# A change to a kernel

A Trainium2 kernel in raw Bass. Each change is traced through the code before it is run; then its result is given, and at the end why.

## The inputs

From the reference program:

~~~python
kernel_name = 'mk_gnn_preln_d2_gnn_r8_53ac95'
~~~

The reference program's inputs, by name, type and shape:

~~~text
x: float32 [6250, 256]
src: int32 [206250]
dst: int32 [206250]
edge_attr_64: float32 [206250, 64]
L0_gnn_W1: float32 [320, 512]
L0_gnn_b1: float32 [512]
L0_gnn_W2: float32 [512, 256]
L0_gnn_b2: float32 [256]
L1_gnn_w_neigh: float32 [256, 256]
L1_gnn_w_self: float32 [256, 256]
L1_gnn_b_self: float32 [256]
~~~

## The kernel

This version passes the check below. Parts that the changes do not touch are left out, as marked.

~~~python
from contextlib import ExitStack
import numpy as np
import concourse.bass as bass
from concourse import mybir
from concourse.alu_op_type import AluOpType as ALU
ACT = mybir.ActivationFunctionType
AX = mybir.AxisListType
F32 = mybir.dt.float32
F16 = mybir.dt.float16
BF16 = mybir.dt.bfloat16
I32 = mybir.dt.int32
U32 = mybir.dt.uint32
P = 128
def gnn_kernel(nc, x, src, dst, edges, w1, b1, w2, b2, wneighT, wselfT, bself, out):
    N, D = x.shape
    E, FE = edges.shape
    HID = w1.shape[1]
    DH = D // P
    HB = HID // P
    CH = 8
    GE = CH * P
    G = -(-E // GE)
    GF = G - 1
    REPEATED = GF * GE - (E - GE)
    G0 = min(G, P)
    G1 = G - G0
    T = 2 * (-(-N // (2 * P)))
    NP = T * P
    TF = N // P
    REST = N - TF * P
    TN = TF + 1
    U = T // 2
    WIN = 48
    NW = -(-N // WIN)
    SLOTS = 6
    PARTS = 3
    FULL = G // SLOTS
    TAIL = G - FULL * SLOTS
    LAG = PARTS - 1
    H0 = 7, 7 + U
    XL = 8
    XPARTS = TF // XL
    SPAN = 3
    BODIES = (FULL - H0[0]) // SPAN
    REMAIN = G - (H0[0] + BODIES * SPAN) * SLOTS
    BESIDE = BODIES
    NEED = -(-4 * P // (SPAN * SLOTS))
    LIMIT = NEED, 4 * P - NEED * SLOTS * H0[0]
    NM = 2 * P
    SL = P
    CB = NP // 2 // P
    CT = P // 2
    KEYS = 2 * TN
    SC = 8
    ST = CT // SC
    BC = SC // 2
    KB = 7
    GB = 4
    DB = CB - GB
    DT = 2 * DB
    GT = TN - DT
    NK = DB // KB
    CYCLE = 6
    GW = 32
    GC = 10
    GR = 2 * (P // GW) * GC
    GHALF = GC * (P // GW) // 2
    BURSTS = 2 * GT
    KEY0 = U // 2 - 3
    NOKEY = 1024.0
    SCALE = 2048.0
    EPS = 1e-5
    assert 0 < TAIL < SLOTS and G1 < P and FULL > H0[1] and U % SPAN == 1 and U % 2 == 1
    assert TF % XL == 0 and XPARTS < H0[0] and FE == 64 and NP >= N + WIN and 2 * P >= NEED * LAG
    assert DT == CYCLE * GT and T == TN + 1 and DB % KB == 0 and CB == U and BC * KEYS <= 512
    assert KEY0 == BESIDE + 1 and NK == 3 and E < 2 ** 24 and GR <= P and GB * GR <= 512
    ctx = ExitStack()
    with ctx:
        def sb(name, shape, dt):
            return ctx.enter_context(nc.sbuf_tensor(name, shape, dt))
        def sem(name):
            return ctx.enter_context(nc.semaphore(name))
        def sems(name, n=2):
            return [sem(f"{name}{q}") for q in range(n)]
        table = nc.dram_tensor("h1_table", (NP, 2 * D), F16).ap()
        xr = sb("xr", [P, T, D], F32)
        hreg = sb("hreg", [P, T, D], F32)
        h0T = hreg[:, :, :].rearrange("p t (h n) -> p t h n", h=DH)
        htab = hreg[:, :, :].rearrange("p t d -> p (t d)").bitcast(F16).rearrange("p (t d) -> p t d", t=T)
        sumT = hreg[:, :, :].rearrange("p t d -> p (t d)").rearrange("p (h n) -> p h n", h=DH)
        areg = sb("areg", [P, NP], F32)
        acc = areg
        adj = areg[:, :].bitcast(BF16)[:, 0:2 * P * TN].rearrange("p (q n h) -> p q n h", q=2, n=P)
        rs1 = sb("rs1", [P, T], F32)
        nm1 = sb("nm1", [P, T], F32)
        cntN = sb("cntN", [P, T], F32)
        invT = sb("invT", [P, T], F32)
        wide = sb("wide", [P, 5 * HID + 2 * GB * SL + max(G * CH, GHALF * D - 5 * HID - 2 * GB * SL, 2 * KB * SL)], F32)
        relT = wide[:, 5 * HID + 2 * GB * SL:5 * HID + 2 * GB * SL + G * CH].rearrange("p (g c) -> p g c", c=CH)
        base = sb("base", [1, G], I32)
# ... lines 101 to 108 left out
        gidxf = wide[:, 5 * HID:5 * HID + 2 * GB * SL].rearrange("p (k b s) -> p k b s", k=2, b=GB)
        near = wide[:, 0:GHALF * D].bitcast(F16).rearrange("p (k d) -> p k d", d=2 * D)
        wns = sb("wns", [P, DH, D], F32)
        wss = sb("wss", [P, DH, D], F32)
# ... lines 113 to 165 left out
        neigh16 = more[:, :, :].rearrange("p a s -> p (a s)")
        onenear = neigh16[:, 0:GHALF * GW].rearrange("p (k w) -> p k w", w=GW)
        nearkey = neigh16[:, KB * SL:KB * SL + GB * GR]
        nearsrc = aggn[:, :, :].rearrange("p q n -> p (q n)").bitcast(U32)[:, 0:GB * GR]
# ... lines 170 to 191 left out
        cpl = [ctx.enter_context(nc.psum_tensor(f"couples{n}", [P, 2, 512], F32)) for n in range(2)]
        bank = [cpl[0][:, 0, :], cpl[0][:, 1, :], cpl[1][:, 0, :], cpl[1][:, 1, :]]
        bank16 = bank[1].bitcast(F16)
        bank += [ctx.enter_context(nc.psum_tensor(f"bank{n}", [P, 512], F32))[:, :] for n in range(4, 8)]
        s_raw = sem("s_raw")
        s_base = sem("s_base")
        s_x = sems("s_x_", XPARTS)
        s_w = sem("s_w")
        s_zero = sem("s_zero")
# ... lines 201 to 213 left out
        s_b2 = sem("s_b2")
        s_edges = sems("s_edges_", SLOTS)
        s_oneh = sems("s_oneh_", SLOTS)
        s_esum = sems("s_esum_", SLOTS)
        s_added = sems("s_added_", SLOTS)
        s_acc = sem("s_acc")
        s_cntp = sem("s_cntp")
        s_cnt = sem("s_cnt")
        s_cntT = sem("s_cntT")
        s_totb = sem("s_totb")
        s_startp = sem("s_startp")
        s_start = sem("s_start")
        s_places = sem("s_places")
        s_keys = sem("s_keys")
        s_keytr = sem("s_keytr")
        s_lotr = sem("s_lotr")
        s_keyT = sem("s_keyT")
        s_loT = sem("s_loT")
        s_nopl = sem("s_nopl")
        s_noplp = sem("s_noplp")
        s_flag1 = sem("s_flag1")
        s_agg = sems("s_agg_")
        s_hidp = sems("s_hidp_")
        s_hids = sems("s_hids_")
        s_outp = sems("s_outp_")
        s_x1 = sems("s_x1_")
        s_var1 = sems("s_var1_")
        s_sd1 = sems("s_sd1_")
        s_ln1 = sems("s_ln1_")
        s_hi = sems("s_hi_")
        s_tab = sems("s_tab_")
        s_one = sem("s_one")
        s_cplp = sem("s_cplp")
        s_adj = sem("s_adj")
        s_dense = sem("s_dense")
        s_sumN = sem("s_sumN")
        s_h1 = sem("s_h1")
        s_near = sem("s_near")
        s_nearin = sem("s_nearin")
        s_neartr = sem("s_neartr")
        s_nearsrc = sem("s_nearsrc")
        s_rows = sem("s_rows")
        s_onenear = sem("s_onenear")
        s_burst = sem("s_burst")
        s_trp = sem("s_trp")
        s_trs = sem("s_trs")
        s_outq = sem("s_outq")
        s_res = sem("s_res")
        s_out = sems("s_out_", 3)
        a_tr = sem("a_tr")
        a_trc = sem("a_trc")
        a_edges = sem("a_edges")
        a_oneh = sem("a_oneh")
        a_sum = sem("a_sum")
        a_group = sem("a_group")
        n_raw = sem("n_raw")
        n_rawf = sem("n_rawf")
        n_tr = sem("n_tr")
        n_trc = sem("n_trc")
        n_table = sem("n_table")
        n_h = sem("n_h")
        n_hT = sem("n_hT")
        n_hTs = sem("n_hTs")
        n_selfp = sem("n_selfp")
        n_self = sem("n_self")
        n_stage = sem("n_stage")
        n_rows = sem("n_rows")
        n_oneb = sem("n_oneb")
        n_sum = sem("n_sum")
        n_group = sem("n_group")
        n_done = sem("n_done")
        n_sumc = sem("n_sumc")
        n_neighp = sem("n_neighp")
        n_res = sem("n_res")
        n_out = sem("n_out")
        def edge_rows(g):
            return edges[bass.ds(g * GE, GE), :].rearrange("(p c) f -> p (c f)", c=CH)
        last_edge_rows = edges[E - GE:E, :].rearrange("(p c) f -> p (c f)", c=CH)
        def in_windows(eng):
            eng.wait_ge(s_flag, 1)
            return eng.value_load(flag[0:1, 0:1], min_val=0, max_val=1) < 1
        def in_places(eng):
            eng.wait_ge(s_flag1, 1)
            return eng.value_load(flag[0:1, 1:2], min_val=0, max_val=1) < 1
        def later(i):
            return not isinstance(i, int) or i > 0
        def group_at(k, j):
            return H0[0] + SPAN * k + j // SLOTS, j % SLOTS
        def loop(eng, body, first, end, step=1):
            with eng.Fori(first, end, step) as i:
                body(i)
        def load_index_table(sp, into, done, v):
            sp.dma_start(into[0:G0, 0, :], v[0:G0 * GE].rearrange("(g j) -> g j", g=G0)).then_inc(done, 16)
            sp.dma_start(into[0:G1 - 1, 1, :], v[G0 * GE:GF * GE].rearrange("(g j) -> g j", g=G1 - 1)).then_inc(done, 16)
            sp.dma_start(into[G1 - 1:G1, 1, :], v[E - GE:E].rearrange("(g j) -> g j", g=1)).then_inc(done, 16)
        def transpose_table(pe, into, tab, c):
            for b, m in ((0, G0), (1, G1)):
                ins = pe.transpose(into[:, b * P:b * P + m],
                                   tab[0:m, b, :].rearrange("g (p c) -> g c p", c=CH)[:, c, :], ident[0:m, 0:m])
            return ins
        def mask_repeated(pool, v):
            return pool.affine_select(out=v, in_=v, compare_op=ALU.is_ge, fill=-NOKEY * 8, base=-REPEATED,
                                      pattern=[[1, CH]] + [[0, 2]] * (len(v.shape) - 2), channel_multiplier=CH)
        def tile_pairs(v, g):
            return v[:, bass.ds(g, 1), :, :].rearrange("p a c d -> p (a c) d")
        def tile_of(v, t):
            return v[:, bass.ds(t, 1), :].rearrange("p a d -> p (a d)")
        block = ctx.enter_context(nc.Block())
        @block.sync
        def _(sp):
            load_index_table(sp, rawi, s_raw, dst)
            def load(i, q, rows_of=None):
                if later(i):
                    sp.wait_ge(s_esum[q], i)
                sp.dma_start(edg[:, q, :, :].rearrange("p c f -> p (c f)"),
                             edge_rows(SLOTS * i + q) if rows_of is None else rows_of).then_inc(s_edges[q], 16)
            for q in range(SLOTS):
                load(0, q)
            with nc.allow_non_contiguous_dma(reason="one index of each group"):
                sp.dma_start(base[0:1, 0:GF], dst[0:GF * GE].rearrange("(g j) -> j g", g=GF)[0:1, :]).then_inc(s_base, 16)
            sp.dma_start(base[0:1, GF:G], dst[E - GE:E - GE + 1].rearrange("(a b) -> a b", a=1)).then_inc(s_base, 16)
            def load_x(part):
                t = part * XL
                sp.dma_start(xr[:, t:t + XL, :],
                             x[t * P:(t + XL) * P, :].rearrange("(t p) d -> p t d", p=P)).then_inc(s_x[part], 16)
                if part == XPARTS - 1:
                    sp.dma_start(xr[0:REST, TF, :], x[TF * P:N, :]).then_inc(s_x[part], 16)
            def load_weights():
                sp.dma_start(b2bc[:, :], b2.rearrange("(a n) -> a n", a=1).broadcast_to([P, D])).then_inc(s_w, 16)
                sp.dma_start(bsbc[:, :], bself.rearrange("(a n) -> a n", a=1).broadcast_to([P, D])).then_inc(s_w, 16)
                sp.dma_start(w1a[0:FE, :], w1[0:FE, :]).then_inc(s_w, 16)
                sp.dma_start(w1b[:, :, :], w1[FE:FE + D, :].rearrange("(h p) n -> p h n", p=P)).then_inc(s_w, 16)
                sp.dma_start(w2s[:, :, :], w2.rearrange("(h p) n -> p h n", p=P)).then_inc(s_w, 16)
                sp.dma_start(wns[:, :, :], wneighT.rearrange("(h p) n -> p h n", p=P)).then_inc(s_w, 16)
                sp.dma_start(wss[:, :, :], wselfT.rearrange("(h p) n -> p h n", p=P)).then_inc(s_w, 16)
                with nc.allow_non_contiguous_dma(reason="a bias on the partitions"):
                    sp.dma_start(b1T[:, :], b1.rearrange("(h p) -> p h", p=P)).then_inc(s_w, 16)
            sp.wait_ge(s_zero, 2)
            load_x(0)
            with sp.If(in_windows(sp)):
                def load_slots(i):
                    for q in range(SLOTS):
                        load(i, q)
# ... lines 357 to 369 left out
                def load_any(g, rows_of=None):
                    sp.wait_ge(a_group, g)
                    sp.dma_start(edg[:, 0, :, :].rearrange("p c f -> p (c f)"),
                                 edge_rows(g) if rows_of is None else rows_of).then_inc(a_edges, 16)
                loop(sp, load_any, 1, GF)
                load_any(GF, last_edge_rows)
            def store_h1(i, q):
                u = 2 * i + q
                sp.wait_ge(s_tab[q], i + 1)
                sp.dma_start(table[bass.ds(2 * u * P, 2 * P), :].rearrange("(t p) d -> p t d", p=P),
                             htab[:, bass.ds(2 * u, 2), :]).then_inc(n_table, 16)
            def store_two(i):
                store_h1(i, 0)
                store_h1(i, 1)
            loop(sp, store_two, 0, U // 2)
            store_h1(U // 2, 0)
            with sp.If(in_places(sp)):
                def result(t, m, q, n=P):
                    sp.wait_ge(s_res, m + 1)
                    sp.dma_start(out[bass.ds(t * P, n), :], finished[q][0:n, :]).then_inc(s_out[q], 16)
                def cycle(i, last=False):
                    for c in range(CYCLE):
                        result(CYCLE * i + c, (CYCLE + 1) * i + c, c % 2)
                    result(DT + i, (CYCLE + 1) * i + CYCLE, 2, REST if last else P)
                loop(sp, cycle, 0, GT - 1)
                cycle(GT - 1, last=True)
                sp.wait_ge(s_out[0], 16 * (DT // 2))
                sp.wait_ge(s_out[1], 16 * (DT // 2))
                sp.wait_ge(s_out[2], 16 * GT)
            with sp.Else():
                sp.wait_ge(s_adj, ST)
                load_index_table(sp, raw1i[:, 0], n_raw, dst)
                load_index_table(sp, raw1i[:, 1], n_raw, src)
                def any_result(t, n=P):
                    sp.wait_ge(n_res, t + 1)
                    sp.dma_start(out[bass.ds(t * P, n), :], hbuf[0:n, 0, 0, :]).then_inc(n_out, 16)
# ... lines 406 to 409 left out
        def _(pool):
# ... lines 411 to 431 left out
            pool.affine_select(out=ident[:, :], in_=ident[:, :], compare_op=ALU.not_equal, fill=1.0,
                               base=0, pattern=[[-1, P]], channel_multiplier=1)
            pool.drain()
            pool.tensor_copy(ident16[:, :], ident[:, :])
            for k in range(2):
                pool.affine_select(out=below[:, k, :], in_=below[:, k, :], compare_op=ALU.is_ge, fill=1.0,
                                   base=k * P, pattern=[[-2, P]], channel_multiplier=1)
                pool.affine_select(out=below_windows[:, k, :].rearrange("p (t c w) -> p t c w", t=2, c=GC),
                                   in_=below_windows[:, k, :].rearrange("p (t c w) -> p t c w", t=2, c=GC),
                                   compare_op=ALU.is_ge, fill=1.0, base=k * P, pattern=[[-P, 2], [0, GC], [-GW, P // GW]],
                                   channel_multiplier=1)
            pool.affine_select(out=tiles_before[:, :], in_=tiles_before[:, :], compare_op=ALU.is_ge, fill=1.0,
                               base=0, pattern=[[-2, CB]], channel_multiplier=1).then_inc(s_const, 1)
            pool.memset(acc[:, :], 0.0).then_inc(s_const, 1)
            pool.memset(aggn[:, :, :], 0.0)
            pool.wait_ge(s_idx_act, CH)
            mask_repeated(pool, relP[:, GF, :, :]).then_inc(s_masked, 1)
            def add_b2(u):
                pool.wait_ge(s_h0, 2 * u + 2)
                v = xr[:, bass.ds(2 * u, 2), :]
                pool.tensor_tensor(v, v, b2bc[:, :].unsqueeze(1).broadcast_to([P, 2, D]), ALU.add).then_inc(s_b2, 1)
            with pool.If(in_windows(pool)):
                pool.wait_ge(s_w, 8 * 16)
                loop(pool, add_b2, 0, U)
            with pool.Else():
                pool.wait_ge(a_trc, CH)
                mask_repeated(pool, dstT0[:, GF, :]).then_inc(s_masked, 1)
                pool.wait_ge(s_w, 8 * 16)
                loop(pool, add_b2, 0, U)
            pool.wait_ge(s_start, 1)
            for b in range(DB):
                for k, v in enumerate((dst, src)):
                    pool.indirect_dma_start(kreg[:, k, b, :], None, v.rearrange("(e a) -> e a", a=1),
                                            bass.IndirectOffsetOnAxis(ap=startu[:, b:b + 1], axis=0)).then_inc(s_places, 16)
                if b % KB == KB - 1:
                    pool.wait_ge(s_places, 16 * 2 * (b + 1))
            for b in range(GB):
                for k, v in enumerate((dst, src)):
                    pool.indirect_dma_start(gidx[0:GR, k, b, :], None, v.rearrange("(e a) -> e a", a=1),
                                            bass.IndirectOffsetOnAxis(ap=gstart[:, b:b + 1], axis=0)).then_inc(s_near, 16)
            with pool.If(in_places(pool)):
                pool.wait_ge(n_table, 16 * U)
                pool.wait_ge(s_nearsrc, 1)
                for n in range(BURSTS):
                    if n > 0:
                        pool.wait_ge(s_burst, n)
                    for k in range(GHALF):
                        pool.wait_ge(s_cplp, min((CYCLE // 2 * n + 1) * ST + k, DT * ST))
                        pool.indirect_dma_start(near[:, k, :], None, table,
                                                bass.IndirectOffsetOnAxis(ap=nearsrc[:, n * GHALF + k:n * GHALF + k + 1],
                                                                          axis=0)).then_inc(s_rows, 16)
            with pool.Else():
                pool.wait_ge(n_trc, 2 * CH)
                mask_repeated(pool, dstT1[:, GF, :]).then_inc(s_masked, 2)
                def any_group(n):
                    pool.wait_ge(n_table, 16 * U)
                    pool.wait_ge(n_stage, n)
                    for c in range(CH):
                        pool.indirect_dma_start(rows[:, c, :], None, table,
                                                bass.IndirectOffsetOnAxis(ap=stage[:, c:c + 1], axis=0)).then_inc(n_rows, 16)
                loop(pool, any_group, 1, G + 1)
        @block.scalar
        def _(act):
            for c in range(CH):
                act.wait_ge(s_idx_tr, c + 1)
                act.activation(relP[:, :, c, :], bank[c % 2][:, 0:G].unsqueeze(2).broadcast_to([P, G, 2]),
                               ACT.Copy).then_inc(s_idx_act, 1)
            unused = hids[:, :, :, :].rearrange("p q b n -> p (q b) n")
            def passes(part):
                lo, hi = part * XL, (part + 1) * XL if part < XPARTS - 1 else T
                act.wait_ge(s_x[part], 32 if part == XPARTS - 1 else 16)
                for t in range(lo, hi):
                    if t % 8 == 0:
                        act.drain()
                    act.activation(unused[:, t % 8, :], xr[:, t, :], ACT.Copy, accum_out=ln0[:, 0, t:t + 1])
                act.drain()
                act.activation(ln0[:, 1, lo:hi], ln0[:, 0, lo:hi], ACT.Copy, scale=-1.0 / D)
                act.drain()
                for t in range(lo, hi):
                    if t % 8 == 0 and t > lo:
                        act.drain()
                    act.activation(unused[:, t % 8, :], xr[:, t, :], ACT.Square, bias=ln0[:, 1, t:t + 1], scale=1.0,
                                   accum_out=ln0[:, 2, t:t + 1])
# ... lines 515 to 519 left out
            def hidden(i, q, own=0):
                if later(i):
                    act.wait_ge(s_outp[q], i)
                for k in range(2):
                    act.wait_ge(s_hidp[q], 2 * i + k + 1)
                    for b in range(2):
                        ins = act.activation(hids[:, q, 2 * k + b, :], bank[4 + k - 2 * q * own][:, b * NM:(b + 1) * NM],
                                             ACT.Relu, bias=b1T[:, 2 * k + b:2 * k + b + 1])
                    ins.then_inc(s_hids[q], 1)
            def sd_of(i, q):
                act.wait_ge(s_var1[q], i + 1)
                act.activation(sd[:, q, :], ve[:, q, :], ACT.Sqrt).then_inc(s_sd1[q], 1)
            def h1(i, q):
                u = 2 * i + q
                act.wait_ge(s_ln1[q], i + 1)
                act.activation(rs1[:, bass.ds(2 * u, 2)], rsq[:, q, :], ACT.Copy)
                act.activation(nm1[:, bass.ds(2 * u, 2)], nmq[:, q, :], ACT.Copy)
                if later(i):
                    act.wait_ge(s_tab[q], i)
                for t in range(2):
                    act.activation(hbuf[:, q, t, :], tile_of(xr, 2 * u + t),
                                   ACT.Relu, bias=nmq[:, q, t:t + 1], scale=rsq[:, q, t:t + 1])
                act.drain()
                act.activation(htab[:, bass.ds(2 * u, 2), 0:D], hbuf[:, q, :, :], ACT.Copy).then_inc(s_hi[q], 1)
            def h0(u):
                if later(u):
                    act.wait_ge(s_h0tr, u)
                else:
                    act.wait_ge(s_ln0, 1)
                for t in range(2):
                    act.activation(h0buf[:, t, :], tile_of(xr, 2 * u + t), ACT.Relu, bias=ln0[:, 5, bass.ds(2 * u + t, 1)],
                                   scale=ln0[:, 4, bass.ds(2 * u + t, 1)]).then_inc(s_h0, 1)
            def copy_h0(u):
                act.wait_ge(s_h0tr, u + 1)
                act.activation(h0T[:, bass.ds(2 * u, 2), :, :],
                               bank[3].rearrange("p (t h n) -> p t h n", t=2, h=DH), ACT.Copy).then_inc(s_h0T, 1)
# ... lines 556 to 590 left out
                def both_h0(u):
                    h0(u)
                    copy_h0(u)
                both_h0(0)
                loop(act, both_h0, 1, U)
                def any_layer0(i):
                    hidden(i, 0)
                    hidden(i, 1)
                    for q in range(2):
                        sd_of(i, q)
                    for q in range(2):
                        h1(i, q)
                any_layer0(0)
                loop(act, any_layer0, 1, BESIDE)
            def copy_keys(n):
                act.wait_ge(s_keytr, n + 1)
                act.activation(pairs16[:, 0, bass.ds(n * KB * P, KB * P), :],
                               bank16[:, 0:KB * P].unsqueeze(2).broadcast_to([P, KB * P, 2]), ACT.Copy).then_inc(s_keyT, 1)
            def copy_places(n):
                act.wait_ge(s_lotr, n + 1)
                act.activation(pairs16[:, 1, bass.ds(n * KB * P, KB * P), :],
                               bank16[:, 0:KB * P].unsqueeze(2).broadcast_to([P, KB * P, 2]), ACT.Copy).then_inc(s_loT, 1)
            def layer0(i, n=None):
                hidden(i, 0)
                hidden(i, 1, own=1)
                if n is not None:
                    copy_keys(n)
                for q in range(2):
                    sd_of(i, q)
                for q in range(2):
                    h1(i, q)
                if n is not None:
                    copy_places(n)
# ... lines 624 to 631 left out
            def copy_counts(t, par, s):
                act.wait_ge(s_cplp, t * ST + s + 1)
                step = adj[:, par, :, :].rearrange("p n h -> p (n h)")[:, s * SC * KEYS:(s + 1) * SC * KEYS]
                act.activation(step.rearrange("p (a k) -> p a k", a=2),
                               cpl[s % 2][:, :, 0:BC * KEYS], ACT.Copy).then_inc(s_adj, 1)
            def h1_tile(t, m):
                if later(m):
                    act.wait_ge(s_trp, m)
                act.activation(h1buf[:, :], tile_of(xr, t), ACT.Relu,
                               bias=nm1[:, bass.ds(t, 1)], scale=rs1[:, bass.ds(t, 1)]).then_inc(s_h1, 1)
            def copy_transposed(m):
                act.wait_ge(s_trp, m + 1)
                if later(m):
                    act.wait_ge(s_outq, m)
                act.activation(bothT, bank[6][:, :], ACT.Copy).then_inc(s_trs, 1)
            for s in range(ST):
                copy_counts(0, 0, s)
            with act.If(in_places(act)):
                def tile(i, c, first=False, last=False):
                    t, m = CYCLE * i + c, (CYCLE + 1) * i + c - 1
                    if not first and not last:
                        act.wait_ge(s_dense, t)
                    for s in range(ST):
                        if not last:
                            copy_counts(t + 1, (c + 1) % 2, s)
                        if not first:
# ... lines 658 to 661 left out
                            if c == 0 and s == 4:
                                h1_tile(DT + i - 1, m)
                            if c == 0 and s == 5:
                                copy_transposed(m)
                tile(0, 0, first=True)
                for c in range(1, CYCLE):
                    tile(0, c)
                with act.Fori(1, GT - 1) as i:
                    for c in range(CYCLE):
                        tile(i, c)
                for c in range(CYCLE):
                    tile(GT - 1, c, last=(c == CYCLE - 1))
                m = (CYCLE + 1) * GT - 2
                h1_tile(DT - 1, m)
                copy_transposed(m)
                h1_tile(TN - 1, m + 1)
# ... lines 678 to 683 left out
                def self_part(t):
                    if later(t):
                        act.wait_ge(n_hT, t)
                    act.activation(hbuf[:, 0, 0, :], tile_of(xr, t), ACT.Relu,
                                   bias=nm1[:, bass.ds(t, 1)], scale=rs1[:, bass.ds(t, 1)]).then_inc(n_h, 1)
                    act.wait_ge(n_hT, t + 1)
                    if later(t):
                        act.wait_ge(n_selfp, t)
                    act.activation(hbuf[:, 0, 1, :], bank[4][:, 0:D], ACT.Copy).then_inc(n_hTs, 1)
                self_part(0)
                loop(act, self_part, 1, TN)
                def any_src(g):
                    if later(g):
                        act.wait_ge(n_group, g)
                    act.activation(stage[:, :], tile_of(srcT, g), ACT.Copy).then_inc(n_stage, 1)
# ... lines 699 to 701 left out
                def copy_sums(t):
                    if later(t):
                        act.wait_ge(n_neighp, t)
                    act.activation(hids[:, 0, 0, :].rearrange("p (h n) -> p h n", h=DH),
                                   sumT[:, :, bass.ds(t * P, P)], ACT.Copy).then_inc(n_sumc, 1)
# ... lines 707 to 709 left out
        def _(pe):
# ... lines 711 to 718 left out
            def h0tr(u):
                pe.wait_ge(s_h0, 2 * u + 2)
                if later(u):
                    pe.wait_ge(s_h0T, u)
                for t in range(2):
                    for h in range(DH):
                        ins = pe.transpose(bank[3][:, (t * DH + h) * P:(t * DH + h + 1) * P],
                                           h0buf[:, t, h * P:(h + 1) * P], ident[:, :])
                ins.then_inc(s_h0tr, 1)
            def edge_sums(into, q):
                k = q % PARTS
                for c in range(CH):
                    pe.matmul(into[0:FE, 0:WIN], edg[:, q, c, :], oneh[:, k, c, :], start=(c == 0), stop=(c == CH - 1))
                    ins = pe.matmul(into[FE:P, 0:WIN], ones_top, oneh_top[:, k, c, :], start=(c == 0),
                                    stop=(c == CH - 1))
                return ins
            def hidden(i, q, k, own=0):
                u = 2 * i + q
# ... lines 737 to 754 left out
            def outer(i, q, t):
                if t == 0:
                    if later(i):
                        pe.wait_ge(s_x1[q], i)
                    pe.wait_ge(s_hids[q], 2 * i + 2)
                for b in range(HB):
                    ins = pe.matmul(bank[6 + q][:, t * D:(t + 1) * D], hids[:, q, b, t * P:(t + 1) * P], w2s[:, b, :],
                                    start=(b == 0), stop=(b == HB - 1))
                if t == 1:
                    ins.then_inc(s_outp[q], 1)
# ... lines 765 to 767 left out
                def group(i, q):
                    pe.wait_ge(s_edges[q], 16 * (i + 1))
                    pe.wait_ge(s_oneh[q], i + 1)
                    if q >= PARTS:
                        pe.wait_ge(s_added[q - PARTS], i + 1)
                    elif later(i):
                        pe.wait_ge(s_added[q - PARTS], i)
                    else:
                        pe.wait_ge(s_idx_act, CH)
                    edge_sums(bank[q % PARTS], q).then_inc(s_esum[q], 1)
                def groups(i):
                    for q in range(SLOTS):
                        group(i, q)
                def span(k, i=None, pairs=SPAN, size=SPAN * SLOTS):
                    for j in range(SPAN * SLOTS):
                        if j < size:
                            group(*group_at(k, j))
                        if i is not None and j in parts:
                            part, a, b = parts[j]
                            part(i, a, b)
                        if j % SLOTS == SLOTS - 1 and j // SLOTS < pairs:
                            h0tr(SPAN * k + j // SLOTS)
# ... lines 790 to 805 left out
                def any_group(g):
                    with pe.Fori(0, NW) as w:
                        if later(g):
                            pe.wait_ge(a_edges, 16 * g)
                        else:
                            pe.wait_ge(s_edges[0], 16)
                        pe.wait_ge(a_oneh, g * NW + w + 1)
                        edge_sums(bank[0], 0).then_inc(a_sum, 1)
# ... lines 814 to 816 left out
                def any_layer0(i):
                    for part, a, b in parts.values():
                        part(i, a, b)
# ... lines 820 to 836 left out
            def key_transposes(n, v, done):
                pe.wait_ge(s_keys, n + 1)
                if done is s_lotr:
                    pe.wait_ge(s_keyT, n + 1)
                elif later(n):
                    pe.wait_ge(s_loT, n)
                for j in range(KB):
                    ins = pe.transpose(bank16[:, j * P:(j + 1) * P], v[:, j * SL:(j + 1) * SL], ident16[:, :])
                ins.then_inc(done, 1)
            def layer0(i, n=None):
                for q in range(2):
                    for k in range(2):
                        hidden(i, q, k, own=1)
                if n is not None:
                    key_transposes(n, key16[n % 2], s_keytr)
                for q in range(2):
                    outer(i, q, 0)
                    outer(i, q, 1)
                if n is not None:
                    key_transposes(n, lo16[n % 2], s_lotr)
# ... lines 857 to 875 left out
            def couples(t, s):
                n = t * ST + s
                pe.wait_ge(s_one, n + 1)
                if isinstance(n, int) and n < 2:
                    pe.wait_ge(s_loT, NK)
                else:
                    pe.wait_ge(s_adj, n - 1)
                q = s % 2
                for c in range(SC):
                    ins = pe.matmul(cpl[q][:, c // BC, (c % BC) * KEYS:(c % BC + 1) * KEYS], onesrc[:, q, c, :],
                                    onekey[:, q, c, :], start=True, stop=True)
                ins.then_inc(s_cplp, 1)
            def dense(t, par, h0_, h1_):
                for h in range(h0_, h1_):
                    ins = pe.matmul(bank[4 + par], adj[:, par, :, h], htab[:, h, :], start=(h == 0), stop=(h == TN - 1))
                return ins
            def transposes(m):
                pe.wait_ge(s_sumN, m + 1)
                pe.wait_ge(s_h1, m + 1)
                if later(m):
                    pe.wait_ge(s_trs, m)
                for k, v in enumerate((sumN, h1buf)):
                    for h in range(DH):
                        ins = pe.transpose(bank[6][:, (2 * k + h) * P:(2 * k + h + 1) * P], v[:, h * P:(h + 1) * P], ident[:, :])
                ins.then_inc(s_trp, 1)
            def products(m, into):
                pe.wait_ge(s_trs, m + 1)
                for k, w in enumerate((wns, wss)):
                    for h in range(DH):
                        ins = pe.matmul(into[:, 0:D], bothT[:, (2 * k + h) * P:(2 * k + h + 1) * P], w[:, h, :],
                                        start=(k == 0 and h == 0), stop=(k == 1 and h == DH - 1))
                ins.then_inc(s_outq, 1)
            def near_sums(n, half, before):
                if before is not None:
                    pe.wait_ge(s_res, before)
                pe.wait_ge(s_rows, 16 * GHALF * (n + 1))
                pe.wait_ge(s_onenear, n + 1)
                for k in range(GHALF):
                    w = k % (P // GW)
                    ins = pe.matmul(bank[7][w * GW:(w + 1) * GW, :], onenear[:, k, :], near[:, k, :],
                                    start=(half == 0 and k < P // GW), stop=(half == 1 and k >= GHALF - P // GW))
                ins.then_inc(s_burst, 1)
            for s in range(ST):
                couples(0, s)
            with pe.If(in_places(pe)):
                cut = [TN * s // ST for s in range(ST + 1)]
                def tile(i, c, first=False, last=False):
                    t, par, m = CYCLE * i + c, c % 2, (CYCLE + 1) * i + c - 1
                    pe.wait_ge(s_adj, t * ST + ST)
                    if isinstance(i, int) and i == 0 and c < 2:
                        pe.wait_ge(s_nearsrc, 1)
                    else:
                        pe.wait_ge(s_res, m - (c < 2))
                    for s in range(ST):
                        if not last:
                            couples(t + 1, s)
                        ins = dense(t, par, cut[s], cut[s + 1])
                        if not first:
                            if s == 2:
                                transposes(m - (c == 0))
                            if s == 4:
                                products(m - (c == 0), bank[5 - par])
                            if c == 0 and s == 5:
                                transposes(m)
                            if c == 0 and s == 6:
                                products(m, bank[7])
                    ins.then_inc(s_dense, 1)
                    if c == CYCLE // 2 - 1:
                        near_sums(2 * i, 0, (CYCLE + 1) * i if later(i) else None)
                    if c == CYCLE - 1:
                        near_sums(2 * i + 1, 1, None)
                tile(0, 0, first=True)
                for c in range(1, CYCLE):
                    tile(0, c)
                with pe.Fori(1, GT - 1) as i:
                    for c in range(CYCLE):
                        tile(i, c)
                for c in range(CYCLE):
                    tile(GT - 1, c, last=(c == CYCLE - 1))
                m = (CYCLE + 1) * GT - 2
                transposes(m)
                products(m, bank[5])
                transposes(m + 1)
                products(m + 1, bank[7])
            with pe.Else():
                pe.wait_ge(s_adj, ST)
                for c in range(CH):
                    for k in range(2):
# ... lines 964 to 985 left out
                def any_sums(g):
                    with pe.Fori(0, NW) as w:
                        pe.wait_ge(n_rows, 16 * CH * (g + 1))
                        pe.wait_ge(n_oneb, g * NW + w + 1)
                        for h in range(DH):
                            for c in range(CH):
                                for k in range(2):
                                    ins = pe.matmul(bank[0][:, h * WIN:(h + 1) * WIN],
                                                    rows[:, c, k * D + h * P:k * D + (h + 1) * P], oneb[:, c, :],
                                                    start=(c == 0 and k == 0), stop=(c == CH - 1 and k == 1))
                        ins.then_inc(n_sum, 1)
                loop(pe, any_sums, 0, G)
                def neigh(t):
                    pe.wait_ge(n_sumc, t + 1)
                    if later(t):
                        pe.wait_ge(n_res, t)
                    for h in range(DH):
                        ins = pe.matmul(bank[6][:, 0:D], hids[:, 0, 0, h * P:(h + 1) * P], wns[:, h, :],
                                        start=(h == 0), stop=(h == DH - 1))
                    ins.then_inc(n_neighp, 1)
# ... lines 1006 to 1008 left out
        def _(dve):
# ... lines 1010 to 1018 left out
            for b, m in ((0, G0), (1, G1)):
                dve.tensor_reduce(viol[0:m, 2 * b + 1:2 * b + 2], relr[0:m, b, :], AX.X, ALU.max)
                dve.tensor_reduce(viol[0:m, 2 * b + 2:2 * b + 3], relr[0:m, b, :], AX.X, ALU.min)
                dve.tensor_tensor(viol[0:m, 8 + b:9 + b], limit[0:m, b:b + 1], raw[0:m, b, 0:1], ALU.subtract)
            dve.drain()
            dve.tensor_scalar(viol[:, 5:6], viol[:, 1:2], viol[:, 3:4], float(WIN - 1), ALU.max, ALU.subtract)
            dve.tensor_scalar(viol[:, 6:7], viol[:, 2:3], viol[:, 4:5], -1.0, ALU.min, ALU.mult)
            dve.drain()
            dve.tensor_tensor(viol[:, 7:8], viol[:, 5:6], viol[:, 6:7], ALU.max)
# ... lines 1028 to 1032 left out
            dve.drain()
            dve.tensor_scalar(flag[0:1, 0:1], viol[0:1, 7:8], 0.0, 1.0, ALU.max, ALU.min).then_inc(s_flag, 1)
            def layernorm0():
                dve.wait_ge(s_sd0, 1)
                dve.reciprocal(ln0[:, 4, :], ln0[:, 3, :])
                dve.drain()
                dve.tensor_tensor(ln0[:, 5, :], ln0[:, 4, :], ln0[:, 1, :], ALU.mult).then_inc(s_ln0, 1)
            def add_window(into, start, part):
                v = into[..., bass.ds(start, WIN)]
                return dve.tensor_tensor(v, v, part, ALU.add)
            def in_window(o, rel):
                return dve.tensor_tensor(o, iota[:, :].unsqueeze(1).broadcast_to([P, CH, WIN]),
                                         rel.unsqueeze(2).broadcast_to([P, CH, WIN]), ALU.is_equal)
            def inverse(i, q, half):
                v = deg[:, half * P:(half + 1) * P]
                dve.tensor_scalar(v, acc[FE:P, bass.ds((2 * i + q) * NM + half * P, P)], 1.0, None, ALU.max)
                dve.drain()
                dve.reciprocal(v, v)
            def mean_edges(i, q):
                dve.drain()
                if later(i):
                    dve.wait_ge(s_hidp[q], 2 * i)
                dve.tensor_tensor(aggn[0:FE, q, :], acc[0:FE, bass.ds((2 * i + q) * NM, NM)], deg[:, :],
                                  ALU.mult).then_inc(s_agg[q], 1)
            def add_x(i, q):
                v = xr[:, bass.ds(2 * (2 * i + q), 2), :]
                dve.wait_ge(s_b2, 2 * i + q + 1)
                dve.wait_ge(s_outp[q], i + 1)
                dve.tensor_tensor(v, v, bank[6 + q][:, :].rearrange("p (t d) -> p t d", t=2), ALU.add).then_inc(s_x1[q], 1)
            def stats(i, q):
                dve.drain()
                for t in range(2):
                    dve.bn_stats(st6[:, q, t, :], tile_of(xr, 2 * (2 * i + q) + t))
                dve.drain()
            def variance(i, q):
                dve.drain()
                for t in range(2):
                    dve.bn_aggr(mv[:, q, t, :], st6[:, q, t, :])
                dve.drain()
                dve.tensor_scalar(ve[:, q, :], mv[:, q, :, 1], EPS, None, ALU.add).then_inc(s_var1[q], 1)
            def x1_stats(i, q):
                add_x(i, q)
                stats(i, q)
                variance(i, q)
            def ln1(i, q):
                dve.wait_ge(s_sd1[q], i + 1)
                dve.reciprocal(sd[:, q, :], sd[:, q, :])
                dve.drain()
                dve.tensor_scalar(rsq[:, q, :], sd[:, q, :], SCALE, None, ALU.mult)
                dve.scalar_tensor_tensor(nmq[:, q, :], mv[:, q, :, 0], -SCALE, sd[:, q, :], ALU.mult,
                                         ALU.mult).then_inc(s_ln1[q], 1)
            def low_part(i, q):
                u = 2 * i + q
                dve.wait_ge(s_hi[q], i + 1)
                dve.tensor_tensor(htab[:, bass.ds(2 * u, 2), D:2 * D], hbuf[:, q, :, :], htab[:, bass.ds(2 * u, 2), 0:D],
                                  ALU.subtract).then_inc(s_tab[q], 1)
            def all_means(i, q):
                dve.drain()
                inverse(i, q, 0)
                inverse(i, q, 1)
                mean_edges(i, q)
            def keys(n):
                frm = kreg[:, 1, bass.ds(n * KB, KB), :].rearrange("p b s -> p (b s)")
                dve.wait_ge(s_places, 16 * 2 * KB * (n + 1))
                dve.drain()
                if n >= 2:
# ... lines 1099 to 1109 left out
                dve.tensor_reduce(noplace[:, bass.ds(n, 1)], away, AX.X, ALU.add)
                dve.scalar_tensor_tensor(key16[n % 2], key, NOKEY, away, ALU.min, ALU.max).then_inc(s_keys, 1)
            def layer0(i, n=None, last=False):
                all_means(i + 1, 0)
                if not last:
                    all_means(i + 1, 1)
                x1_stats(i, 0)
                x1_stats(i, 1)
                ln1(i, 0)
                ln1(i, 1)
                if n is not None:
                    keys(n)
                low_part(i, 0)
                low_part(i, 1)
# ... lines 1124 to 1129 left out
            with dve.If(in_windows(dve)):
                def prepare(i, q):
                    in_window(oneh[:, q % PARTS, :, :], tile_pairs(relP, SLOTS * i + q)[:, :, 0]).then_inc(s_oneh[q], 1)
                def start_of(i, q):
                    return dve.value_load(base[0:1, bass.ds(SLOTS * i + q, 1)], min_val=0, max_val=N - 1)
                def add(i, q, start=None):
                    if start is None:
                        start = start_of(i, q)
                    dve.wait_ge(s_esum[q], i + 1)
                    if q > 0:
                        dve.wait_ge(s_added[q - 1], i + 1)
                    elif later(i):
                        dve.wait_ge(s_added[SLOTS - 1], i)
                    add_window(acc[:, :], start, bank[q % PARTS][:, 0:WIN]).then_inc(s_added[q], 1)
                def step(i, q, between=()):
                    prepare(i, q)
                    due = (i, q - LAG) if q >= LAG else (i - 1, q + SLOTS - LAG) if later(i) else None
                    start = due and start_of(*due)
                    for part, *which in between:
                        part(*which)
                    if due:
                        add(*due, start)
                def slots(i):
                    for q in range(SLOTS):
                        step(i, q)
# ... lines 1155 to 1158 left out
                def span(k, size=SPAN * SLOTS):
                    for j in range(SPAN * SLOTS):
                        between = [(part, k - back, *which) for at, back, part, *which in parts
                                   if at == j and (not isinstance(k, int) or k >= back)]
                        if j < size:
                            step(*group_at(k, j), between)
                        else:
                            for part, *which in between:
                                part(*which)
# ... lines 1168 to 1184 left out
                def any_group(g):
                    dve.memset(wstart[:, :], 0.0)
                    dve.drain()
                    with dve.Fori(0, NW) as w:
                        dve.tensor_scalar(relw[:, :], tile_of(dstT0, g), wstart[:, 0:1], None, ALU.subtract)
                        dve.drain()
                        dve.tensor_scalar(wstart[:, :], wstart[:, :], float(WIN), None, ALU.add)
                        in_window(oneh[:, 0, :, :], relw[:, :]).then_inc(a_oneh, 1)
                        dve.wait_ge(a_sum, g * NW + w + 1)
                        add_window(acc[:, :], w * WIN, bank[0][:, 0:WIN])
                        dve.drain()
                    dve.nop().then_inc(a_group, 1)
# ... lines 1197 to 1226 left out
            dve.wait_ge(s_startp, 1)
            dve.tensor_scalar(gstart[:, :], bank[1][0:GR, 0:GB], gchunk[:, 2:3], float(E - SL), ALU.add, ALU.min)
            dve.tensor_scalar(gshift[:, :], bank[1][0:GR, 0:GB], gchunk[:, 2:3], float(E - SL), ALU.add, ALU.subtract)
            dve.tensor_scalar(startu[:, :], bank[0][:, 0:DB], float(E - SL), None, ALU.min).then_inc(s_start, 1)
            for n in range(4):
                layer0(BESIDE + n, n if n < NK else None, last=(n == 3))
            dve.wait_ge(s_near, 16 * 2 * GB)
            late = away[0:GR, 0:GB * SL].rearrange("p (b s) -> p b s", b=GB)
            dve.drain()
# ... lines 1236 to 1258 left out
            def twice(n, k):
                return pairs16[:, k, bass.ds(n * SC, SC), :]
            def one_hots(t, s):
                n = t * ST + s
                q = s % 2
                if not isinstance(n, int) or n >= 2:
                    dve.wait_ge(s_cplp, n - 1)
                for o, k, size in ((onesrc, 1, P), (onekey, 0, KEYS)):
                    ins = dve.tensor_tensor(o[:, q, :, :].rearrange("p c (v d) -> p c v d", d=2),
                                            iota16[:, 0:size].rearrange("p (v d) -> p v d", d=2).unsqueeze(1)
                                            .broadcast_to([P, SC, size // 2, 2]),
                                            twice(n, k).unsqueeze(2).broadcast_to([P, SC, size // 2, 2]), ALU.is_equal)
                ins.then_inc(s_one, 1)
            dve.wait_ge(s_loT, 1)
            for s in range(ST):
                one_hots(0, s)
            dve.wait_ge(s_loT, NK)
# ... lines 1276 to 1280 left out
            with dve.If(in_places(dve)):
                def sum_parts(t, m, done, count, frm):
                    dve.wait_ge(done, count)
                    if later(m):
                        dve.wait_ge(s_trp, m)
                    inv = invT[:, bass.ds(t, 1)]
                    dve.tensor_scalar(sumN[:, :], frm[:, 0:D], inv, None, ALU.mult)
                    dve.drain()
                    dve.scalar_tensor_tensor(sumN[:, :], frm[:, D:2 * D], inv, sumN[:, :], ALU.mult,
                                             ALU.add).then_inc(s_sumN, 1)
                def result(t, m, q, stored, frm):
                    dve.wait_ge(s_outq, m + 1)
                    if stored is not None:
                        dve.wait_ge(s_out[q], 16 * stored)
                    dve.scalar_tensor_tensor(finished[q], frm[:, 0:D], 1.0 / SCALE, bsbc[:, :], ALU.mult, ALU.add)
                    dve.drain()
                    dve.tensor_tensor(finished[q], finished[q], tile_of(xr, t), ALU.add).then_inc(s_res, 1)
                def one_near(n):
                    if later(n):
                        dve.wait_ge(s_burst, n)
                    dve.tensor_tensor(onenear, iota16[:, 0:GW].unsqueeze(1).broadcast_to([P, GHALF, GW]),
                                      nearkey[:, bass.ds(n * GHALF, GHALF)].unsqueeze(2).broadcast_to([P, GHALF, GW]),
                                      ALU.is_equal).then_inc(s_onenear, 1)
                def tile(i, c, first=False, last=False):
                    t, m, par = CYCLE * i + c, (CYCLE + 1) * i + c - 1, c % 2
                    before = m - (c == 0)
                    for s in range(ST):
                        if not last:
                            one_hots(t + 1, s)
                        if s == 0 and c == CYCLE // 2 - 1:
                            one_near(2 * i)
                        if s == 0 and c == CYCLE - 1:
                            one_near(2 * i + 1)
                        if first:
# ... lines 1315 to 1317 left out
                        if c == 0 and s == 3:
                            sum_parts(DT + i - 1, m, s_burst, 2 * i, bank[7])
                        if s == 6:
                            stored = CYCLE // 2 * i + (c - 1) // 2
                            result(t - 1, before, 1 - par, stored if later(stored) else None, bank[5 - par])
                        if c == 0 and s == 7:
                            result(DT + i - 1, m, 2, i - 1 if not isinstance(i, int) or i > 1 else None, bank[7])
                tile(0, 0, first=True)
                for c in range(1, CYCLE):
                    tile(0, c)
                with dve.Fori(1, GT - 1) as i:
                    for c in range(CYCLE):
                        tile(i, c)
                for c in range(CYCLE):
                    tile(GT - 1, c, last=(c == CYCLE - 1))
                m = (CYCLE + 1) * GT - 2
                sum_parts(DT - 1, m, s_dense, DT, bank[5])
                result(DT - 1, m, 1, DT // 2 - 1, bank[5])
                sum_parts(TN - 1, m + 1, s_burst, BURSTS, bank[7])
                result(TN - 1, m + 1, 2, GT - 1, bank[7])
# ... lines 1338 to 1347 left out
                def self_add(t):
                    dve.wait_ge(n_selfp, t + 1)
                    v = tile_of(xr, t)
                    dve.scalar_tensor_tensor(v, bank[5][:, 0:D], 1.0 / SCALE, v, ALU.mult, ALU.add).then_inc(n_self, 1)
                    dve.drain()
                    dve.tensor_tensor(v, v, bsbc[:, :], ALU.add)
# ... lines 1354 to 1369 left out
                def any_result(t):
                    dve.wait_ge(n_neighp, t + 1)
                    if later(t):
                        dve.wait_ge(n_out, 16 * t)
                    dve.scalar_tensor_tensor(hbuf[:, 0, 0, :], bank[6][:, 0:D], invT[:, bass.ds(t, 1)], tile_of(xr, t),
                                             ALU.mult, ALU.add).then_inc(n_res, 1)
                any_result(0)
                loop(dve, any_result, 1, TN)
_INS = ["x", "src", "dst", "edge_attr_64", "L0_gnn_W1", "L0_gnn_b1", "L0_gnn_W2", "L0_gnn_b2",
        "L1_gnn_w_neigh", "L1_gnn_w_self", "L1_gnn_b_self"]
_TRANSPOSED = ("L1_gnn_w_neigh", "L1_gnn_w_self")
def kernel(**inputs):
# ... lines 1382 to 1387 left out
    for name in _INS:
# ... lines 1389 to 1391 left out
        args.append(nc.dram_tensor(f"in_{name}_dram", a.shape, _mybir.dt.from_np(a.dtype), kind="ExternalInput").ap())
    n, d = inputs["x"].shape
    out = nc.dram_tensor("out_dram", (n, d), _mybir.dt.float32, kind="ExternalOutput").ap()
    gnn_kernel(nc, *args, out)
    r = _run(nc, [arrays], core_ids=[0])
    return r.results[0]["out_dram"]
~~~

## The check

Each version is built for the chip and then run in the instruction-level simulator with its race detector on. The run must end, and the outputs must be finite and agree with the reference within bounds. A version can fail by a data race, a semaphore race, a deadlock, NaN or inf, wrong values, a read of memory that it has not written, or a refusal by the build. The simulator fills memory that was never written with NaN and refuses most reads of bytes that still belong to an earlier tile.

## Change 1, to the kernel above

~~~diff
--- before.py
+++ after.py
@@ -461,12 +461,16 @@
             pool.wait_ge(s_start, 1)
             for b in range(DB):
                 for k, v in enumerate((dst, src)):
+                    if 2 * b + k > 2:
+                        pool.wait_ge(s_places, 16 * (2 * b + k - 2))
                     pool.indirect_dma_start(kreg[:, k, b, :], None, v.rearrange("(e a) -> e a", a=1),
                                             bass.IndirectOffsetOnAxis(ap=startu[:, b:b + 1], axis=0)).then_inc(s_places, 16)
                 if b % KB == KB - 1:
                     pool.wait_ge(s_places, 16 * 2 * (b + 1))
             for b in range(GB):
                 for k, v in enumerate((dst, src)):
+                    if 2 * b + k > 2:
+                        pool.wait_ge(s_near, 16 * (2 * b + k - 2))
                     pool.indirect_dma_start(gidx[0:GR, k, b, :], None, v.rearrange("(e a) -> e a", a=1),
                                             bass.IndirectOffsetOnAxis(ap=gstart[:, b:b + 1], axis=0)).then_inc(s_near, 16)
             with pool.If(in_places(pool)):
~~~

### Trace

1. Hunk, first part: in the `kreg` gather loop, Pool gets `pool.wait_ge(s_places, 16 * (2 * b + k - 2))` before each gather with `2 * b + k > 2`. Second part: the `gidx` loop gets the same wait on `s_near`. Touched: semaphores `s_places` and `s_near`. No buffer, bank, shape, tile or index changes.

2. Constants. `NK = DB // KB` is asserted equal to 3 with KB = 7 and `DB % KB == 0`, so DB = 21. With GB = 4, CB = 25. The first loop issues 42 gathers and the second issues 8. Let j = 2b + k be the gather's number.

3. Can a new wait ask for more than will arrive? Before gather j, j gathers (0 to j-1) have been issued, each worth 16, and the wait asks for 16(j-2). At j = 3 it asks for 16 out of 48 to come; at j = 41, 624 out of 656. In the second loop, j = 7 asks for 80 out of 112. Every target lies below what is already issued, and no gather waits on Pool. No deadlock follows from these lines.

4. Do the new waits alter the totals? The increments are still one of 16 per gather. `pool.wait_ge(s_places, 16 * 2 * (b + 1))` at b = 6, 13, 20 asks for 224, 448, 672, the full issued sum each time. DVE's `dve.wait_ge(s_places, 16 * 2 * KB * (n + 1))` asks for the same three values, and `dve.wait_ge(s_near, 16 * 2 * GB)` asks for 128, the full sum. Those waits keep their meaning.

5. Data hazards: do two gathers share a destination? `kreg[:, k, b, :]` and `gidx[0:GR, k, b, :]` are distinct for every pair (k, b). The offsets `startu` and `gstart` are written on DVE before the `s_start` increment, and Pool has `pool.wait_ge(s_start, 1)`. The added waits only delay Pool, so no existing order is lost.

6. Which increments can meet a new wait? First trips: gathers 0, 1 and 2 are issued with no wait between them, all incrementing `s_places`. Before gather 3 Pool waits for 16. The Trainium skill's DMA page states that a DMA's 16 increments come from engines finishing independently, and that two DMAs in flight on one semaphore can fill each other's count. Here 16 may be gather 0's sixteen, or some of gather 0's with some of gather 1's or 2's. The wait does not identify gather 0.

7. Could the queue's order close this? Completion is not program order for DMAs. The same page says nothing orders DMAs across the 16 engines, and several gathers on the Pool queue do not finish one after another by rule. No line between gathers 0, 1 and 2 waits for one before the next is issued, so the ambiguity stands.

8. Middle trip: after b = 6 the full wait for 224 drains everything. Gather 14 then asks for 192, gather 15 for 208 and gather 16 for 224, all already met by finished gathers. Gather 17 asks for 240 while 14, 15 and 16 are in flight: their increments take the count from 224 to 272, so any of the three can supply the sixteen. The ambiguity returns in each block of seven.

9. Last trips: gather 41 asks for 624. In `s_near`, no full wait stands inside the loop; j = 3 asks for 16 with gathers 0 to 2 outstanding, and j = 7 asks for 80 with at least two possibly outstanding. The same pattern holds throughout.

10. Does harmless use excuse it? Nothing reads `kreg` or `gidx` on the strength of the partial counts, so values stay right. Yet the semaphore's own condition is met by unordered increments, which is the form that the race detector looks for. By contrast, the visible waits on shared DMA semaphores, such as `s_w` at 8 * 16 and `s_places` at block ends, are for complete sums, with further issue held behind them.

11. Forecast: build legality, data order and progress all close. The remaining fault is the partial wait for 16 on `s_places` before gather 3, with three gathers in flight on one semaphore. It is met first, and the `s_near` waits repeat it. A semaphore race is expected; the remaining doubt is whether the detector treats Pool's gathers as finishing in order.

Verdict before the run: it fails with a semaphore race (chance of passing: 17 in 100).

### Result

The version failed with a semaphore race.

~~~text
SemaphoreRace: Pool (I-583) waits for semaphore $155 s_places >= 16, which can be met by Pool (I-574) (incremented it to 16) and also by Pool (I-580) (incremented it to 48): on hardware the wait may pass after either.
~~~

## Trying a fix

Step 6 found it: I-583 is the wait before gather 3, for `s_places` >= 16; I-574, at 16, is gather 0 and I-580, at 48, is gather 2. Complete sums, before every third gather, keep three in flight; `s_near`, step 9's repeat, needs the same.

~~~diff
--- before.py
+++ after.py
@@ -462,6 +462,6 @@
             for b in range(DB):
                 for k, v in enumerate((dst, src)):
-                    if 2 * b + k > 2:
-                        pool.wait_ge(s_places, 16 * (2 * b + k - 2))
+                    if 2 * b + k > 0 and (2 * b + k) % 3 == 0:
+                        pool.wait_ge(s_places, 16 * (2 * b + k))
                     pool.indirect_dma_start(kreg[:, k, b, :], None, v.rearrange("(e a) -> e a", a=1),
                                             bass.IndirectOffsetOnAxis(ap=startu[:, b:b + 1], axis=0)).then_inc(s_places, 16)
@@ -470,6 +470,6 @@
             for b in range(GB):
                 for k, v in enumerate((dst, src)):
-                    if 2 * b + k > 2:
-                        pool.wait_ge(s_near, 16 * (2 * b + k - 2))
+                    if 2 * b + k > 0 and (2 * b + k) % 3 == 0:
+                        pool.wait_ge(s_near, 16 * (2 * b + k))
                     pool.indirect_dma_start(gidx[0:GR, k, b, :], None, v.rearrange("(e a) -> e a", a=1),
                                             bass.IndirectOffsetOnAxis(ap=gstart[:, b:b + 1], axis=0)).then_inc(s_near, 16)
~~~

Each new wait asks for everything issued so far: 48 before gather 3, 624 before gather 39, and 48 and 96 on `s_near`. Later increments are ordered after the wait, so none can stand in. At most three gathers are in flight, and no target exceeds the issued sum. The block-end and DVE waits keep their complete sums. Little risk remains beyond an unseen user of either semaphore in the left-out lines. Chance of passing: 95 in 100.

The patched version passed the check.

The run confirms that the patched version passes; it was not run on a chip. The patch cures the fault, since every new wait asks for all that was issued. It gives up the sliding window: gather 3 now also waits for gathers 1 and 2, so gathers go in batches of at most three. The run tested both hunks together, so the need for the `s_near` one is not proven by a run of its own.

## Why change 1 failed

The deciding rule, supported by the Trainium skill's DMA page, is that where several gathers in flight raise one semaphore and none is ordered after another, a count below the full sum of the increments issued so far does not prove which of them have landed. Before the change, Pool's block-end waits asked for such sums. DVE's waits ask for the same sums on `s_places`, and every gather that they do not count is issued only after Pool's own wait for that sum; on `s_near` DVE asks for the whole total.

By the code, an early pass would leave the values right: every gather writes its own slice, and DVE reads behind full counts, `16 * 2 * KB * (n + 1)` and `16 * 2 * GB`. For `gidx` this rests partly on left-out lines, since its reads are not printed. It would only issue the next gather sooner, so the limit of three in flight is not guaranteed. A chip run of this version: not run.

The trace in hindsight. The forecast was right, and for the reported cause. Step 6 decided it, and steps 7 and 8 hold: 42 gathers in the first loop, block sums 224, 448 and 672, and 240 asked with the count going from 224 to 272. The result settles the doubt in step 11: the detector does not take Pool's gathers as finishing in order. The partial `s_near` waits of step 9 were not reported in this run; the patched version replaces both partial waits with waits for complete sums.

To carry over. When a change adds a throttling wait on a semaphore shared by several DMAs, compare its target with the sum of all increments issued by then. A smaller target is safe only if it is already met by increments that the waiting engine knows to have landed (by its own wait or otherwise), or if each increment that it does not count is ordered after the wait, or after the increments that it counts. Where several DMAs in flight can each supply the missing count, it identifies none of them, and the wait races even if no data depends on it.
